# A change to a kernel

A Trainium2 kernel in Tile for eight cores. Each change is traced through the code before it is run; then its result is given, and at the end why.

## The inputs

From the reference program:

~~~python
kernel_name = 'mk_seq_postln_d1_jaxref_r8_d91f28'
~~~

The reference program's inputs, by name, type and shape, before any split over the cores:

~~~text
L0_attn_x: bfloat16 [8, 512, 256]
L0_attn_w_qkv: bfloat16 [256, 768]
L0_attn_w_out: bfloat16 [256, 256]
L0_ffn_gate_w: bfloat16 [16, 256]
L0_ffn_gate_b: bfloat16 [16]
L0_ffn_w1: bfloat16 [16, 176, 256]
L0_ffn_b1: bfloat16 [16, 176]
L0_ffn_w2: bfloat16 [16, 256, 176]
L0_ffn_b2: bfloat16 [16, 256]
L0_ffn_w3: bfloat16 [16, 176, 256]
L0_ffn_b3: bfloat16 [16, 176]
L0_ffn_ws1: bfloat16 [352, 256]
L0_ffn_bs1: bfloat16 [352]
L0_ffn_ws2: bfloat16 [256, 352]
L0_ffn_bs2: bfloat16 [256]
L0_ffn_ws3: bfloat16 [352, 256]
L0_ffn_bs3: bfloat16 [352]
~~~

## The kernel

This version passes the check below.

~~~python
import concourse.bass as bass
import concourse.tile as tile
from concourse import mybir
BF = mybir.dt.bfloat16
F32 = mybir.dt.float32
FH = mybir.dt.float16
AF = mybir.ActivationFunctionType
ALU = mybir.AluOpType
AX = mybir.AxisListType
NT = 25
def input_shard_spec():
    return {"L0_attn_x": (("core_a", "core_b", "hbm"), None, None)}
def kernel(tc, ins, outs):
    nc = tc.nc
    x2 = ins["L0_attn_x"][:, :, :].rearrange("a s d -> (a s) d")
    out = outs[0]
    PE, DVE, ACT, POOL, SP = nc.tensor, nc.vector, nc.scalar, nc.gpsimd, nc.sync
    with tc.sbuf_pool(name="const", bufs=1) as cp, tc.sbuf_pool(name="work", bufs=2) as wk, \
            tc.tile_pool(name="dr", bufs=1, space=bass.MemoryType.DRAM) as dp, \
            tc.psum_pool(name="ps", bufs=1) as ps:
        with tc.block(schedule_with_timeline_sim=True):
            xT = cp.tile([128, 2, 512], BF, name="xT")
            wq = cp.tile([128, 2, 768], BF, name="wq")
            SP.dma_start_transpose(out=xT[:], in_=x2)
            wqd = ins["L0_attn_w_qkv"][:, :].rearrange("(k p) c -> p k c", p=128)
            ACT.dma_start(out=wq[:, :, 0:512], in_=wqd[:, :, 0:512])
            ACT.dma_start(out=wq[:, :, 512:768], in_=wqd[:, :, 512:768])
            wo = cp.tile([128, 2, 256], BF, name="wo")
            ACT.dma_start(out=wo[:], in_=ins["L0_attn_w_out"][:, :].rearrange("(k p) c -> p k c", p=128))
            bn = cp.tile([128, 128], BF, name="bn")
            b2a = cp.tile([17, 256], BF, name="b2a")
            gb = cp.tile([128, 16], BF, name="gb")
            gwT = cp.tile([128, 2, 16], BF, name="gwT")
            w1T = cp.tile([128, 2, 3168], BF, name="w1T")
            w3T = cp.tile([128, 2, 3168], BF, name="w3T")
            w2T = cp.tile([128, NT, 2, 128], BF, name="w2T")
            w2n = [cp.tile([128, 3200], BF, name=f"w2n{i}") for i in range(2)]
            wz = cp.tile([128, 512], BF, name="wz")
            DVE.memset(wz[:], 0.0)
            DVE.memset(bn[:], 0.0)
            for dt in range(2):
                DVE.memset(w2n[dt][:, 3168:3200], 0.0)
            SP.dma_start_transpose(out=gwT[:], in_=ins["L0_ffn_gate_w"][:, :])
            SP.dma_start_transpose(out=w1T[:, :, 0:2816], in_=ins["L0_ffn_w1"][:, :, :].rearrange("e h d -> (e h) d"))
            SP.dma_start_transpose(out=w3T[:, :, 0:2816], in_=ins["L0_ffn_w3"][:, :, :].rearrange("e h d -> (e h) d"))
            SP.dma_start_transpose(out=w1T[:, :, 2816:3168], in_=ins["L0_ffn_ws1"][:, :])
            SP.dma_start_transpose(out=w3T[:, :, 2816:3168], in_=ins["L0_ffn_ws3"][:, :])
            for dt in range(2):
                ds = slice(dt * 128, dt * 128 + 128)
                SP.dma_start(out=w2n[dt][:, 2816:3168], in_=ins["L0_ffn_ws2"][ds, :])
                SP.dma_start(out=w2n[dt][:, 0:2816].rearrange("p (e h) -> p e h", e=16),
                             in_=ins["L0_ffn_w2"][:, ds, :].rearrange("e d h -> d e h"))
            SP.dma_start_transpose(out=w2T[:, :, 0, :], in_=w2n[0][:])
            pm = cp.tile([128, 2], F32, name="pm")
            pz = cp.tile([128, 4], F32, name="pz")
            POOL.memset(pz[:], 1.0)
            POOL.affine_select(pz[:], pz[:], [[-32, 4]], ALU.is_ge, 0.0, base=0, channel_multiplier=1)
            POOL.affine_select(pz[:], pz[:], [[32, 4]], ALU.is_ge, 0.0, base=15, channel_multiplier=-1)
            POOL.tensor_tensor(pz[:, 0:2], pz[:, 0:2], pz[:, 2:4], op=ALU.add)
            POOL.tensor_tensor(pm[:, 0:1], pz[:, 0:1], pz[:, 1:2], op=ALU.add)
            POOL.tensor_scalar(pm[:, 1:2], pm[:, 0:1], -1.0, 1.0, op0=ALU.mult, op1=ALU.add)
            ident = cp.tile([128, 128], BF, name="ident")
            POOL.memset(ident[:], 1.0)
            POOL.affine_select(ident[:], ident[:], [[1, 128]], ALU.is_equal, 0.0, base=0, channel_multiplier=-1)
            warm = cp.tile([128, 1], F32, name="warm")
            ACT.activation(warm[:], wz[:, 0:1], AF.Exp)
            mhalf = cp.tile([128, 2], F32, name="mhalf")
            POOL.memset(mhalf[:], -0.5)
            for r0, bm, bs in ((0, "L0_ffn_b1", "L0_ffn_bs1"), (32, "L0_ffn_b3", "L0_ffn_bs3")):
                POOL.dma_start(out=bn[r0:r0 + 22, :], in_=ins[bm][:, :].flatten().rearrange("(t p) -> t p", p=128))
                POOL.dma_start(out=bn[r0 + 22:r0 + 24, :], in_=ins[bs][0:256].rearrange("(t p) -> t p", p=128))
                POOL.dma_start(out=bn[r0 + 24:r0 + 25, 0:96], in_=ins[bs][256:352].rearrange("(t p) -> t p", p=96))
            POOL.dma_start(out=gb[:], in_=ins["L0_ffn_gate_b"][:].partition_broadcast(128))
            POOL.dma_start(out=b2a[0:16, :], in_=ins["L0_ffn_b2"][:, :])
            POOL.dma_start(out=b2a[16:17, :], in_=ins["L0_ffn_bs2"][:].rearrange("(o d) -> o d", o=1))
            cmask = cp.tile([128, 128], BF, name="cmask")
            POOL.memset(cmask[:], 0.0)
            POOL.affine_select(cmask[:], cmask[:], [[-1, 128]], ALU.is_ge, -1e30, base=0, channel_multiplier=1)
            idh = cp.tile([128, 128], FH, name="idh")
            idf = cp.tile([128, 128], F32, name="idf")
            def identities():
                DVE.tensor_scalar(gwT[:], gwT[:], 0.5, None, op0=ALU.mult)
                DVE.tensor_copy(idh[:], ident[:])
                DVE.tensor_copy(idf[:], ident[:])
            qT = [cp.tile([128, 2, 256], FH, name=f"qT{i}") for i in range(2)]
            kP = [[cp.tile([128, 2, 256], FH, name=f"kP{i}{par}") for par in range(2)] for i in range(2)]
            kT = [cp.tile([128, 8, 2, 256], FH, name=f"kT{i}") for i in range(2)]
            vaug = cp.tile([128, 4, 16, 17], FH, name="vaug")
            DVE.memset(vaug[:, :, :, 16:17], 1.0)
            chunks = [(0, 2), (2, 1), (3, 1)]
            NC = len(chunks)
            x1T = [cp.tile([128, 2, 128 * k], BF, name=f"x1T{c}") for c, (_, k) in enumerate(chunks)]
            cwT = [cp.tile([17, 128 * k], BF, name=f"cwT{c}") for c, (_, k) in enumerate(chunks)]
            cB = [cp.tile([128, 22, 128 * k], BF, name=f"cB{c}") for c, (_, k) in enumerate(chunks)]
            mine = [cp.tile([128, 256 * k + 2 * (c == 0)], BF, name=f"mine{c}") for c, (_, k) in enumerate(chunks)]
            every = [cp.tile([128, 8, 256 * k + 2 * (c == 0)], BF, name=f"every{c}") for c, (_, k) in enumerate(chunks)]
            bT = cp.tile([128, 64], F32, name="bT")
            ok = cp.tile([128, 4, 16], F32, name="ok")
            ones = cp.tile([128, 1], F32, name="ones")
            POOL.memset(ones[:], 1.0)
            bh = cp.tile([128, 32], F32, name="bh")
            def proj(p, hf, w0, lo, hi):
                for mt in range(2):
                    for k in range(2):
                        PE.matmul(p[:, mt, lo:hi], lhsT=wq[:, k, w0 + mt * 128:w0 + mt * 128 + 128],
                                  rhs=xT[:, k, hf * 256 + lo:hf * 256 + hi], start=(k == 0), stop=(k == 1), skip_group_check=True)
            def kq0():
                pk = ps.tile([128, 2, 256], F32, name="pk", tag="m")
                pq = ps.tile([128, 2, 256], F32, name="pq", tag="h", bufs=2)
                pk2 = ps.tile([128, 2, 256], F32, name="pk2", tag="o")
                pq2 = ps.tile([128, 2, 256], F32, name="pq2", tag="h", bufs=2)
                proj(pk, 0, 256, 0, 128)
                for par in range(2):
                    DVE.tensor_scalar(kP[0][par][:, :, 0:128], pk[:, :, 0:128], pm[:, par:par + 1], None, op0=ALU.mult)
                proj(pq, 0, 0, 0, 128)
                ACT.activation(qT[0][:, :, 0:128], pq[:, :, 0:128], AF.Copy)
                proj(pk2, 0, 256, 128, 256)
                proj(pq2, 0, 0, 128, 256)
                for par in range(2):
                    DVE.tensor_scalar(kP[0][par][:, :, 128:256], pk2[:, :, 128:256], pm[:, par:par + 1], None, op0=ALU.mult)
                ACT.activation(qT[0][:, :, 128:256], pq2[:, :, 128:256], AF.Copy)
            def slot(hf, r):
                rows = slice(r // 2 * 32, r // 2 * 32 + 32)
                DVE.tensor_copy(kT[hf][rows, r, :, :], kP[hf][r % 2][rows, :, :])
            def kq1():
                p = ps.tile([128, 2, 256], F32, name="pk", tag="m")
                proj(p, 1, 256, 0, 256)
                for par in range(2):
                    DVE.tensor_scalar(kP[1][par][:], p[:], pm[:, par:par + 1], None, op0=ALU.mult)
                p = ps.tile([128, 2, 256], F32, name="pq", tag="h", bufs=2)
                proj(p, 1, 0, 0, 256)
                DVE.tensor_copy(qT[1][:], p[:])
                for r in range(8):
                    slot(1, r)
            def vv(hf):
                p = ps.tile([128, 2, 256], F32, name="qv", tag="h", bufs=2)
                for s in range(2):
                    j = hf * 2 + s
                    for k in range(2):
                        PE.matmul(p[:, s, :], lhsT=xT[:, k, j * 128:j * 128 + 128], rhs=wq[:, k, 512:768],
                                  start=(k == 0), stop=(k == 1))
                DVE.tensor_copy(vaug[:, hf * 2:hf * 2 + 2, :, 0:16], p[:].rearrange("p s (h d) -> p s h d", d=16))
            def biases():
                bps = ps.tile([128, 64], BF, name="bps", tag="m")
                PE.transpose(bps[:], bn[0:64, :], ident[0:64, 0:64])
                DVE.tensor_copy(bT[:], bps[:])
                DVE.tensor_scalar(bh[:], bps[:, 0:32], 0.5, None, op0=ALU.mult)
            units = []
            for j in range(4):
                nh = (4, 2, 1, 1)[j]
                for a in range(8 // nh):
                    if j == 0:
                        units.append((j, [[8 * mt + 4 * a + 2 * s + par for mt in range(2) for par in range(2)] for s in range(2)]))
                    else:
                        units.append((j, [list(range(a * 2 * nh + s * nh, a * 2 * nh + s * nh + nh)) for s in range(2)]))
            def score(unit, sp):
                j, hs = unit
                w, nh = (j + 1) * 128, len(hs[0])
                st = sp.tile([128, 2, 512], F32, name="st", tag="st", bufs=2)
                if j == 0:
                    for gi in range(nh):
                        for s in range(2):
                            h = hs[s][gi]
                            r = (h % 8) // 2
                            PE.matmul(st[:, s, gi * 128:gi * 128 + 128], lhsT=kP[0][h % 2][r * 32:r * 32 + 32, h // 8, 0:128],
                                      rhs=qT[0][r * 32:r * 32 + 32, h // 8, 0:128], start=True, stop=True, tile_position=(r * 32, 0))
                for s in range(2 if j else 0):
                    for gi in range(nh):
                        for i in range(j + 1):
                            h = hs[s][gi]
                            c = gi * w + i * 128
                            PE.matmul(st[:, s, c:c + 128], lhsT=kT[i // 2][:, h % 8, h // 8, (i % 2) * 128:(i % 2) * 128 + 128],
                                      rhs=qT[j // 2][:, h // 8, (j % 2) * 128:(j % 2) * 128 + 128], start=True, stop=True)
                pt = wk.tile([128, 2, 512], FH, name="pt", bufs=4)
                lexp[0] = ACT.activation(pt[:, :, 0:nh * w], st[:, :, 0:nh * w], AF.Exp, scale=0.25)
                dv = pt[:, :, 0:nh * w].rearrange("p s (g w) -> p s g w", g=nh)[:, :, :, j * 128:j * 128 + 128]
                lsel[0] = POOL.affine_select(dv, dv, [[0, 2], [0, nh], [1, 128]], ALU.is_ge, 0.0, base=0, channel_multiplier=-1)
                return pt
            def values(unit, pt, ob):
                j, hs = unit
                o = ob[:, 0:272].rearrange("p (h d) -> p h d", d=17)
                w = (j + 1) * 128
                for s in range(2):
                    for gi, h in enumerate(hs[s]):
                        for i in range(j + 1):
                            c = gi * w + i * 128
                            PE.matmul(o[:, h, :], lhsT=pt[:, s, c:c + 128], rhs=vaug[:, i, h, :], start=(i == 0), stop=(i == j))
            def post(j, ob, check=True):
                o = ob[:, 0:272].rearrange("p (h d) -> p h d", d=17)
                rs = wk.tile([128, 16], F32, name="rs")
                DVE.reciprocal(rs[:], o[:, :, 16])
                att = wk.tile([128, 256], FH, name="att")
                DVE.tensor_tensor(att[:].rearrange("p (h d) -> p h d", d=16), o[:, :, 0:16],
                                  rs[:].unsqueeze(2).to_broadcast([128, 16, 16]), op=ALU.mult)
                if check:
                    lo = wk.tile([128, 16], F32, name="lo")
                    DVE.tensor_scalar(lo[:], o[:, :, 16], SUM_LO, None, op0=ALU.is_ge)
                    DVE.scalar_tensor_tensor(ok[:, j, :], o[:, :, 16], SUM_HI, lo[:], op0=ALU.is_le, op1=ALU.mult)
                    if j == 3:
                        okn = wk.tile([128, 1], F32, name="okn")
                        DVE.tensor_reduce(okn[:], ok[:].rearrange("p j h -> p (j h)"), axis=AX.X, op=ALU.add)
                        DVE.tensor_copy(mine[0][:, 512:514], okn[:].to_broadcast([128, 2]))
                c = max(i for i in range(NC) if chunks[i][0] <= j)
                tt = j - chunks[c][0]
                pt_ = ("m", "h", "m", "m")[j]
                tsl = slice(j * 128, j * 128 + 128)
                csl = slice(tt * 128, tt * 128 + 128)
                ap_ = ps.tile([128, 2, 128], FH, name="ap_", tag=pt_, bufs=1 + (pt_ == "h"))
                for k in range(2):
                    PE.transpose(ap_[:, k, :], att[:, k * 128:k * 128 + 128], idh[:])
                attT = wk.tile([128, 2, 128], FH, name="attT")
                DVE.tensor_copy(attT[:], ap_[:])
                r1 = ps.tile([128, 256], F32, name="r1", tag=pt_, bufs=1 + (pt_ == "h"))
                for k in range(2):
                    PE.matmul(r1[:, k * 128:k * 128 + 128], lhsT=xT[:, k, tsl], rhs=ident[:], start=(k == 0), stop=False,
                              skip_group_check=True)
                for k in range(2):
                    PE.matmul(r1[:], lhsT=attT[:, k, :], rhs=wo[:, k, :], start=False, stop=(k == 1), skip_group_check=True)
                st6 = wk.tile([128, 6], F32, name="st6")
                mv = wk.tile([128, 2], F32, name="mv")
                DVE.bn_stats(st6[:], r1[:])
                DVE.bn_aggr(mv[:], st6[:])
                DVE.tensor_scalar(mv[:, 1:2], mv[:, 1:2], 1e-5, None, op0=ALU.add)
                POOL.tensor_tensor(mv[:, 1:2], mv[:, 1:2], mhalf[:, 0:1], op=ALU.pow)
                x1 = wk.tile([128, 256], F32, name="x1")
                DVE.tensor_scalar(x1[:], r1[:], mv[:, 0:1], mv[:, 1:2], op0=ALU.subtract, op1=ALU.mult)
                xp = ps.tile([128, 2, 128], F32, name="xp", tag=pt_, bufs=1 + (pt_ == "h"))
                for k in range(2):
                    PE.transpose(xp[:, k, :], x1[:, k * 128:k * 128 + 128], idf[:])
                DVE.tensor_copy(x1T[c][:, :, csl], xp[:])
                xlo = wk.tile([128, 2, 128], BF, name="xlo")
                DVE.tensor_tensor(xlo[:], xp[:], x1T[c][:, :, csl], op=ALU.subtract)
                gs = ps.tile([128, 16], F32, name="gs", tag=pt_, bufs=1 + (pt_ == "h"))
                for k in range(2):
                    PE.matmul(gs[:], lhsT=x1T[c][:, k, csl], rhs=gwT[:, k, :], start=(k == 0), stop=False)
                for k in range(2):
                    PE.matmul(gs[:], lhsT=xlo[:, k, :], rhs=gwT[:, k, :], start=False, stop=(k == 1))
                gm = wk.tile([128, 1], F32, name="gm")
                DVE.tensor_reduce(gm[:], gs[:], axis=AX.X, op=ALU.max, negate=True)
                pr = wk.tile([128, 16], F32, name="pr")
                sm = wk.tile([128, 1], F32, name="sm")
                th = wk.tile([128, 16], F32, name="th")
                ACT.activation(th[:], gs[:], AF.Tanh, bias=gm[:])
                DVE.tensor_scalar(pr[:], th[:], -1.0, 1.0, op0=ALU.mult, op1=ALU.add)
                DVE.reciprocal(pr[:], pr[:])
                DVE.scalar_tensor_tensor(pr[:], th[:], 1.0, pr[:], op0=ALU.add, op1=ALU.mult, accum_out=sm[:])
                DVE.reciprocal(sm[:], sm[:])
                DVE.tensor_scalar(pr[:], pr[:], sm[:], None, op0=ALU.mult)
                bi = wk.tile([128, 16], F32, name="bi")
                DVE.tensor_tensor(bi[:], pr[:], gb[:], op=ALU.add)
                t8 = wk.tile([128, 8], F32, name="t8")
                DVE.max(out=t8[:], in_=bi[:])
                cw = wk.tile([128, 17], F32, name="cw")
                POOL.memset(cw[:, 16:17], 1.0)
                DVE.scalar_tensor_tensor(cw[:, 0:16], bi[:], t8[:, 5:6], pr[:], op0=ALU.is_ge, op1=ALU.mult)
                cps = ps.tile([17, 128], F32, name="cps", tag=pt_, bufs=1 + (pt_ == "h"))
                PE.transpose(cps[:], cw[:], idf[:])
                DVE.tensor_copy(cwT[c][:, tt * 128:tt * 128 + 128], cps[:])
                if tt == chunks[c][1] - 1:
                    spread(c, not check)
            def spread(c, again=False):
                W = 128 * chunks[c][1]
                cd = dp.tile([176, W], BF, name=f"cd{c}")
                SP.dma_start(out=cd[:].rearrange("(e m) s -> e m s", m=11),
                             in_=cwT[c][0:16, :].unsqueeze(1).to_broadcast([16, 11, W]))
                if c == 0 and not again:
                    SP.dma_start_transpose(out=w2T[:, :, 1, :], in_=w2n[1][:])
                for q in range(8):
                    SP.dma_start(out=cB[c][q * 16:q * 16 + 16, :, :],
                                 in_=cd[:].rearrange("(t q) s -> q t s", q=8)[q].partition_broadcast(16))
            order = [22, 23, 24] + list(range(22))
            ybank = {}
            def up(c, n, h, tanh):
                t = order[n]
                M = 96 if t == 24 else 128
                W = 128 * chunks[c][1]
                for s, wT in ((0, w1T), (1, w3T)):
                    for k in range(2):
                        PE.matmul(h[0:M, s, 0:W], lhsT=wT[:, k, t * 128:t * 128 + M], rhs=x1T[c][:, k, :],
                                  start=(k == 0), stop=(k == 1))
                g = wk.tile([128, 256], BF, name="g", bufs=14)
                a = wk.tile([128, 256], BF, name="a", bufs=4)
                u = g if t >= 22 else wk.tile([128, 256], BF, name="u", bufs=14)
                if tanh:
                    v = wk.tile([128, 256], BF, name="v", bufs=2)
                    ACT.activation(a[0:M, 0:W], h[0:M, 0, 0:W], AF.Tanh, bias=bh[0:M, t:t + 1], scale=0.5)
                    DVE.tensor_scalar(a[0:M, 0:W], a[0:M, 0:W], 0.5, 0.5, op0=ALU.mult, op1=ALU.add)
                    DVE.scalar_tensor_tensor(v[0:M, 0:W], h[0:M, 0, 0:W], bT[0:M, t:t + 1], a[0:M, 0:W], op0=ALU.add, op1=ALU.mult)
                    a = v
                else:
                    i_act = ACT.activation(a[0:M, 0:W], h[0:M, 0, 0:W], AF.Silu, bias=bT[0:M, t:t + 1])
                    if lexp[0] is not None:
                        tc.add_manual_dep(i_act.ins, lexp[0].ins.name, mybir.DependencyInfo(
                            mybir.DependencyClass.NoSync, mybir.DependencyReason.DATA), reason="act table")
                        lexp[0] = None
                DVE.scalar_tensor_tensor(u[0:M, 0:W], h[0:M, 1, 0:W], bT[0:M, 32 + t:33 + t], a[0:M, 0:W], op0=ALU.add, op1=ALU.mult)
                if t < 22:
                    (POOL if n % 2 else DVE).tensor_tensor(g[:, 0:W], u[:, 0:W], cB[c][:, t, :], op=ALU.mult)
                return (c, n, t, M, g)
            def down(c, n, t, M, g):
                K = chunks[c][1]
                if n == 0:
                    ybank[c] = (ypool[0] if c % 2 == 0 else ps).tile([128, 512], F32, name="y", tag="yo"[c % 2])
                y = ybank[c][:].rearrange("p (t d) -> p t d", t=2)
                if n == 0:
                    for tt in range(K):
                        ts = slice(tt * 128, tt * 128 + 128)
                        PE.matmul(y[:, tt, :], lhsT=cwT[c][:, ts], rhs=b2a[:], start=(tt == 0), stop=False, skip_group_check=True)
                        for k in range(2):
                            PE.matmul(y[:, tt, k * 128:k * 128 + 128], lhsT=x1T[c][:, k, ts], rhs=ident[:], start=False, stop=False,
                                      skip_group_check=True)
                for tt in range(K):
                    PE.matmul(y[:, tt, :], lhsT=g[0:M, tt * 128:tt * 128 + 128],
                              rhs=w2T[0:M, t, :, :].rearrange("p a b -> p (a b)"), start=False, stop=(n == NT - 1),
                              skip_group_check=True)
                if n < NT - 1:
                    return
                mv = wk.tile([128, 2, 2], F32, name="mvb")
                for tt in range(K):
                    st6 = wk.tile([128, 6], F32, name="st6b")
                    DVE.bn_stats(st6[:], y[:, tt, :])
                    DVE.bn_aggr(mv[:, tt, :], st6[:])
                DVE.tensor_scalar(mv[:, 0:K, 1], mv[:, 0:K, 1], 1e-5, None, op0=ALU.add)
                POOL.tensor_tensor(mv[:, 0:K, 1], mv[:, 0:K, 1], mhalf[:, 0:K], op=ALU.pow)
                for tt in range(K):
                    DVE.tensor_scalar(mine[c][:, tt * 256:tt * 256 + 256], y[:, tt, :], mv[:, tt, 0:1], mv[:, tt, 1:2], op0=ALU.subtract, op1=ALU.mult)
            SUM_LO, SUM_HI = 2.0 ** -9, 60000.0
            grp = [list(range(8))]
            def attention_max(j, xp):
                o = ps.tile([128, 512], F32, name="o", tag="o")
                w = (j + 1) * 128
                for h in range(16):
                    mt = h // 8
                    sn = xp.tile([128, 512], F32, name="sn", tag="sn", bufs=2)
                    for i in range(j + 1):
                        PE.matmul(sn[:, i * 128:i * 128 + 128], lhsT=qT[j // 2][:, mt, (j % 2) * 128:(j % 2) * 128 + 128],
                                  rhs=kT[i // 2][:, h % 8, mt, (i % 2) * 128:(i % 2) * 128 + 128], start=True, stop=(i < j))
                    PE.matmul(sn[:, j * 128:w], lhsT=ident[:], rhs=cmask[:], start=False, stop=True)
                    nm = wk.tile([128, 1], F32, name="nm")
                    DVE.tensor_reduce(nm[:], sn[:, 0:w], axis=AX.X, op=ALU.max, negate=True)
                    DVE.tensor_scalar(nm[:], nm[:], 0.25, None, op0=ALU.mult)
                    pt = wk.tile([128, 2, 512], FH, name="pt", bufs=4)
                    ACT.activation(pt[:, 0, 0:w], sn[:, 0:w], AF.Exp, scale=0.25, bias=nm[:])
                    tp = xp.tile([128, 512], FH, name="tp", tag="tp")
                    for i in range(j + 1):
                        PE.transpose(tp[:, i * 128:i * 128 + 128], pt[:, 0, i * 128:i * 128 + 128], idh[:])
                    DVE.tensor_copy(pt[:, 1, 0:w], tp[:, 0:w])
                    for i in range(j + 1):
                        PE.matmul(o[:, h * 17:h * 17 + 17], lhsT=pt[:, 1, i * 128:i * 128 + 128], rhs=vaug[:, i, h, :],
                                  start=(i == 0), stop=(i == j))
                return o
            def redo_with_max():
                with tc.psum_pool(name="xp", bufs=1) as xp:
                    for j in range(4):
                        post(j, attention_max(j, xp), check=False)
                    lexp[0] = None
                    ypool[0] = xp
                    for c in range(NC):
                        for n in range(NT):
                            down(*up(c, n, ps.tile([128, 2, 256], F32, name="h", tag="h", bufs=2), False))
                        send(c)
            def send(c):
                with tc.collective(replica_groups=grp, shared_outs=[every[c][:]], sems=1) as cc:
                    (recv,) = cc.sems
                    inc = cc.remote_dma_broadcast_einops(every[c][:], mine[c][:], remote_sem=recv,
                                                         repeat="R p f -> S p R f")
                    cc.wait_inc(recv, inc, acquire=[every[c][:]])
                t0, K = chunks[c]
                for tt in range(K):
                    for e, r in ((SP, 0), (ACT if c == NC - 1 else SP, 4)):
                        e.dma_start(out=out[r:r + 4, (t0 + tt) * 128:(t0 + tt) * 128 + 128, :].rearrange("r p d -> p r d"),
                                    in_=every[c][:, r:r + 4, tt * 256:tt * 256 + 256])
            lsel, lexp, ypool = [None], [None], [None]
            pend, o, gq = [], None, []
            todo = [(c, n) for c in range(NC) for n in range(NT)]
            UP0, TANH, SCOREP, POSTP = 10, 6, 0, 200
            def flush():
                nonlocal o
                unit, pt = pend.pop(0)
                if o is None:
                    o = ps.tile([128, 512], F32, name="o", tag="o")
                values(unit, pt, o)
                if not pend or pend[0][0][0] != unit[0]:
                    with tc.high_priority(offset=POSTP):
                        post(unit[0], o)
                    o = None
            sp_order = tc.manual_schedule(engines={mybir.EngineType.SP})
            sp_order.__enter__()
            with tc.psum_pool(name="sp", bufs=1) as sp:
                with tc.manual_schedule(engines={mybir.EngineType.PE, mybir.EngineType.DVE}):
                    wp = ps.tile([128, 512], F32, name="wp", tag="o")
                    for _ in range(7):
                        PE.matmul(wp[:], lhsT=wz[:, 0:128], rhs=wz[:], start=True, stop=True)
                    DVE.memset(kT[0][:], 0.0)
                    DVE.tensor_copy(kT[1][:], kT[0][:])
                    kq0()
                    for n in range(2):
                        pend.append((units[n], score(units[n], sp)))
                    for r in range(8):
                        slot(0, r)
                    vv(0)
                    pend.append((units[2], score(units[2], sp)))
                    identities()
                flush()
                for n, unit in enumerate(units):
                    if n < 3:
                        continue
                    with tc.high_priority(offset=SCOREP):
                        pend.append((unit, score(unit, sp)))
                    if n == 3:
                        kq1()
                    if n == 4:
                        vv(1)
                    if n == 5:
                        biases()
                    if len(pend) > 2:
                        flush()
                    if n >= UP0 and n - UP0 < TANH:
                        c, m = todo.pop(0)
                        gq.append(up(c, m, ps.tile([128, 2, 256], F32, name="h", tag="h", bufs=2), True))
            while pend:
                flush()
            tc.hold_ready_signals(grp, lsel[0].ins)
            with tc.psum_pool(name="hp", bufs=1) as hp:
                i = 0
                ypool[0] = hp
                while todo:
                    c, m = todo.pop(0)
                    if i % 5 < 3:
                        h = hp.tile([128, 2, 256], F32, name="h2", tag="h2", bufs=3)
                    else:
                        h = ps.tile([128, 2, 256], F32, name="h", tag="h", bufs=2)
                    gq.append(up(c, m, h, c == 0 and m < TANH))
                    i += 1
                    for _ in range(2):
                        if len(gq) > 3:
                            q = gq.pop(0)
                            down(*q)
                            if q[1] == NT - 1:
                                send(q[0])
                for q in gq:
                    down(*q)
                send(NC - 1)
                nok = wk.tile([128, 1], F32, name="nok")
                DVE.tensor_reduce(nok[:], every[0][:, :, 512], axis=AX.X, op=ALU.add)
                tot = ps.tile([1, 1], F32, name="tot", tag="m")
                PE.matmul(tot[:], lhsT=nok[:], rhs=ones[:], start=True, stop=True)
                toti = cp.tile([1, 1], mybir.dt.int32, name="toti")
                DVE.tensor_copy(toti[:], tot[:])
        good = nc.values_load(toti[0:1, 0:1], min_val=0, max_val=65536)
        with tc.If(good < 65536):
            redo_with_max()
        sp_order.__exit__(None, None, None)
~~~

## The check

Each version is built for the chip and then run in the instruction-level simulator with its race detector on. The run must end, and the outputs must be finite and agree with the reference within bounds. A version can fail by a data race, a semaphore race, a deadlock, NaN or inf, wrong values, a read of memory that it has not written, or a refusal by the build. The simulator fills memory that was never written with NaN and refuses most reads of bytes that still belong to an earlier tile. Tile gives a tile its slot at its first write; tiles of one tag take their slots in the order in which the code first writes them, while other ready work may be reordered; a deadlock over slots is found when the kernel is built.

## Change 1, to the kernel above

~~~diff
--- before.py
+++ after.py
@@ -220,8 +220,7 @@
                 mv = wk.tile([128, 2], F32, name="mv")
                 DVE.bn_stats(st6[:], r1[:])
                 DVE.bn_aggr(mv[:], st6[:])
-                DVE.tensor_scalar(mv[:, 1:2], mv[:, 1:2], 1e-5, None, op0=ALU.add)
-                POOL.tensor_tensor(mv[:, 1:2], mv[:, 1:2], mhalf[:, 0:1], op=ALU.pow)
+                POOL.scalar_tensor_tensor(mv[:, 1:2], mv[:, 1:2], 1e-5, mhalf[:, 0:1], op0=ALU.add, op1=ALU.pow)
                 x1 = wk.tile([128, 256], F32, name="x1")
                 DVE.tensor_scalar(x1[:], r1[:], mv[:, 0:1], mv[:, 1:2], op0=ALU.subtract, op1=ALU.mult)
                 xp = ps.tile([128, 2, 128], F32, name="xp", tag=pt_, bufs=1 + (pt_ == "h"))
@@ -320,8 +319,13 @@
                     st6 = wk.tile([128, 6], F32, name="st6b")
                     DVE.bn_stats(st6[:], y[:, tt, :])
                     DVE.bn_aggr(mv[:, tt, :], st6[:])
-                DVE.tensor_scalar(mv[:, 0:K, 1], mv[:, 0:K, 1], 1e-5, None, op0=ALU.add)
-                POOL.tensor_tensor(mv[:, 0:K, 1], mv[:, 0:K, 1], mhalf[:, 0:K], op=ALU.pow)
+                POOL.scalar_tensor_tensor(mv[:, 0:K, 1], mv[:, 0:K, 1], 1e-5, mhalf[:, 0:K], op0=ALU.add, op1=ALU.pow)
+                if c == NC - 1:
+                    yc = wk.tile([128, 256], F32, name="yc")
+                    DVE.tensor_scalar(yc[:], y[:, 0, :], mv[:, 0, 0:1], None, op0=ALU.subtract)
+                    DVE.tensor_scalar(mine[c][:, 0:128], yc[:, 0:128], mv[:, 0, 1:2], None, op0=ALU.mult)
+                    ACT.activation(mine[c][:, 128:256], yc[:, 128:256], AF.Copy, scale=mv[:, 0, 1:2])
+                    return
                 for tt in range(K):
                     DVE.tensor_scalar(mine[c][:, tt * 256:tt * 256 + 256], y[:, tt, :], mv[:, tt, 0:1], mv[:, tt, 1:2], op0=ALU.subtract, op1=ALU.mult)
             SUM_LO, SUM_HI = 2.0 ** -9, 60000.0
~~~

### Trace

1. The diff, in order.
   - Hunk 1, in `post`: the DVE add of 1e-5 and the POOL pow become one `POOL.scalar_tensor_tensor(mv[:, 1:2], mv[:, 1:2], 1e-5, mhalf[:, 0:1], op0=ALU.add, op1=ALU.pow)`. It touches `mv` [128,2] F32 and `mhalf` [128,2] F32, both in SBUF.
   - Hunk 2a, in `down`: the same fusion on `mv[:, 0:K, 1]` with `mhalf[:, 0:K]`.
   - Hunk 2b, in `down`: for `c == NC - 1`, a new tile `yc` [128,256] F32 (tag yc, bufs 2) and three writes (DVE subtract, DVE mult, ACT Copy with a pointer scale), then `return`.

2. Formula. Does the fused form keep its meaning? It computes (in0 op0 scalar) op1 in1 = (var + 1e-5) ** (-0.5). `POOL.memset(mhalf[:], -0.5)` supplies in1. The old pair did the same in two instructions, so the value is the same up to rounding.

3. Legality on the engine. Is `scalar_tensor_tensor` allowed on POOL? The operands are SBUF, so the no-PSUM rule for GpSimd is met. Before the change POOL issues `tensor_tensor` with `ALU.pow` and `tensor_scalar` with mult/add, so pow and two-op forms each exist on that engine. The kernel's other `scalar_tensor_tensor` calls are all on DVE. The Trainium skill does not say whether the Pool engine takes this opcode; it names `scalar_tensor_tensor` only among Vector instructions in the quadrant check. This stays open as a build risk.

4. Shapes. In `post`, all operands are [128,1]. In `down`, K = 2 for c = 0: `mv[:, 0:2, 1]` is [128,2] with step 2, and `mhalf[:, 0:2]` is [128,2]. K = 1 for c = 1 and 2: [128,1] against [128,1]. The immediate 1e-5 is a plain float. The in-place output has exactly the input's pattern, so each element is read before it is written at the same address.

5. Ordering of `mv`. Does losing the DVE add remove an ordering? `bn_aggr` on DVE writes `mv`; POOL now reads it directly, and Tile tracks that RAW across engines and places the semaphore. The later DVE `x1` reads `mv[:, 1:2]` after POOL, again a tracked RAW. `mv[:, 0:1]` is not written by POOL. In `down`, both `bn_aggr` calls (tt 0 and 1) precede the POOL instruction, and both are inside its dependency.

6. The c = 2 branch. `chunks[2] = (3, 1)`, K = 1, W = 128. `mine[2]` has 256*1 + 0 = 256 columns. The subtract reads `y[:, 0, :]`, 256 columns of the PSUM tile y; for c = 2, c % 2 == 0, so the bank comes from `ypool[0]` with tag "y". All 256 columns were written by the matmuls with tt = 0. `yc` gets 256 columns, columns 0:128 go to `mine` by DVE and 128:256 by ACT. The two halves are disjoint and together cover 256, all that `send(2)` broadcasts.

7. Does the early `return` skip work? Only the `for tt in range(K)` loop follows it, and for K = 1 the branch replaces its sole trip. (y − mean) · rstd is formed with an F32 intermediate, as in the fused form. For c = 0, column 512:514 of `mine` is untouched.

8. The ACT operand: `ACT.activation(..., AF.Copy, scale=mv[:, 0, 1:2])`. Is a pointer scale legal with Copy? The Trainium skill's ScalarE page says scale and bias may be immediates or [128,1] per-partition operands; its table page adds that Copy (id 128) gets its own operand handling in the back end, without forbidding this. No tensor bias is passed. The existing Copy calls in `kq0` pass neither. `mv[:, 0, 1:2]` is [128,1] F32. Copy is filler in every set, so it should need no table switch.

9. Ordering of the last writes. ACT reads `yc` from DVE and `mv` from POOL, both tracked. `send(2)` reads `mine[2]` after two writers on two engines; `remote_dma_broadcast_einops(every[c][:], mine[c][:], ...)` is traced after both, so Tile waits on both. On the redo path, `mine[2]` is rewritten after the first send's read, a WAR over the same tile that now has an ACT writer as well as DVE. It lies inside `tc.If`, after `good`, and Tile tracks that too.

10. Slots and deadlock. `yc` has bufs 2 and is written once on the main path and once in redo; each use ends with its readers. SBUF grows 2 × 1 KiB per partition. The total, roughly: w1T+w3T 25,344; w2T 12,800; w2n 12,800; cB 44 × 512 = 22,528; mine+every near 18.5 KB; kT 16,384; g+u 14,336; pt 8,192; small tiles and the rest some 30 KB. That is near 160 KB against about 208 KiB, so space holds. ACT in `manual_schedule` is not listed, only SP, PE and DVE, so the new ACT instruction is free to be placed.

11. Weighing. Data flow, coverage, shapes and ordering close. The riskiest new access is ACT's write of `mine[c][:, 128:256]`, closed by tracked dependencies into `send`. What remains is whether the builder takes `scalar_tensor_tensor` with pow on POOL; were it refused, that would be met first, at build. The forecast is a pass, with the build refusal as the alternative.

Verdict before the run: it passes the check (chance of passing: 76 in 100).

### Result

The version was refused by the build.

~~~text
ValueError: I-366: Engine Pool is invalid for TensorScalarPtr instruction. Must be DVE. A scalar_tensor_tensor runs only on the Vector engine (DVE), and the compiler refuses the program. Use nc.vector.scalar_tensor_tensor
~~~

## Trying a fix

Step 3 left this open as a build risk. I-366 refuses engine Pool for a `scalar_tensor_tensor`, built as TensorScalarPtr, and names no line. The change wrote two such calls, in `post` and `down`. Each needs a form Pool takes: `tensor_scalar`, with -0.5 as second immediate.

~~~diff
--- before.py
+++ after.py
@@ -221,5 +221,5 @@
                 DVE.bn_stats(st6[:], r1[:])
                 DVE.bn_aggr(mv[:], st6[:])
-                POOL.scalar_tensor_tensor(mv[:, 1:2], mv[:, 1:2], 1e-5, mhalf[:, 0:1], op0=ALU.add, op1=ALU.pow)
+                POOL.tensor_scalar(mv[:, 1:2], mv[:, 1:2], 1e-5, -0.5, op0=ALU.add, op1=ALU.pow)
                 x1 = wk.tile([128, 256], F32, name="x1")
                 DVE.tensor_scalar(x1[:], r1[:], mv[:, 0:1], mv[:, 1:2], op0=ALU.subtract, op1=ALU.mult)
@@ -320,5 +320,5 @@
                     DVE.bn_stats(st6[:], y[:, tt, :])
                     DVE.bn_aggr(mv[:, tt, :], st6[:])
-                POOL.scalar_tensor_tensor(mv[:, 0:K, 1], mv[:, 0:K, 1], 1e-5, mhalf[:, 0:K], op0=ALU.add, op1=ALU.pow)
+                POOL.tensor_scalar(mv[:, 0:K, 1], mv[:, 0:K, 1], 1e-5, -0.5, op0=ALU.add, op1=ALU.pow)
                 if c == NC - 1:
                     yc = wk.tile([128, 256], F32, name="yc")
~~~

Both refused calls are gone, and each add and power stays one Pool instruction with the same value, since `mhalf` held only -0.5. The kernel already builds a two-immediate `POOL.tensor_scalar` for `pm`. New risks are `ALU.pow` in that form on Pool, and the now unread `mhalf`, though `warm` is likewise written and never read. The refusal may have hidden a fault in the ACT Copy with a pointer scale. A pass is likely. Chance of passing: 85 in 100.

The patched version was refused by the build.

~~~text
AssertionError: tensor_scalar on nc.gpsimd: op0=add and op1=pow must each be one of bypass, add, subtract, mult, max, min, is_equal, is_gt, is_ge, is_le, is_lt, the Pool engine's TENSOR_SCALAR op set (neuron-cc: NCC_IXCG966 "Instruction engine check failed (Pool)"; a bit-vector op pair is a Vector-engine-only form there, NCC_IBIR766). not_equal and the bit-vector ops run on nc.vector.tensor_scalar; divide, pow, mod and abs_max on neither engine's tensor_scalar
~~~

### A second try, on top of the first

The first fault is gone: no message names `scalar_tensor_tensor`. The patch fell short, because it put the power into a form that does not have it. The assertion lists the eleven ops of Pool's `tensor_scalar`; `op0=add` is among them, `op1=pow` is not, and it adds that pow runs on neither engine's `tensor_scalar`. Both patched calls, in `post` and in `down`, carry `op1=ALU.pow`, so both need mending. The form known to build is the original `POOL.tensor_tensor` against `mhalf`, which has one op and no scalar, so the 1e-5 needs its own instruction. A repair must split the pair again. Placing the add on Pool, just before the power, keeps the change's aim of having no DVE instruction between `bn_aggr` and the power; the split branch for `c == NC - 1` stays.

~~~diff
--- before.py
+++ after.py
@@ -221,5 +221,6 @@
                 DVE.bn_stats(st6[:], r1[:])
                 DVE.bn_aggr(mv[:], st6[:])
-                POOL.tensor_scalar(mv[:, 1:2], mv[:, 1:2], 1e-5, -0.5, op0=ALU.add, op1=ALU.pow)
+                POOL.tensor_scalar(mv[:, 1:2], mv[:, 1:2], 1e-5, None, op0=ALU.add)
+                POOL.tensor_tensor(mv[:, 1:2], mv[:, 1:2], mhalf[:, 0:1], op=ALU.pow)
                 x1 = wk.tile([128, 256], F32, name="x1")
                 DVE.tensor_scalar(x1[:], r1[:], mv[:, 0:1], mv[:, 1:2], op0=ALU.subtract, op1=ALU.mult)
@@ -320,5 +321,6 @@
                     DVE.bn_stats(st6[:], y[:, tt, :])
                     DVE.bn_aggr(mv[:, tt, :], st6[:])
-                POOL.tensor_scalar(mv[:, 0:K, 1], mv[:, 0:K, 1], 1e-5, -0.5, op0=ALU.add, op1=ALU.pow)
+                POOL.tensor_scalar(mv[:, 0:K, 1], mv[:, 0:K, 1], 1e-5, None, op0=ALU.add)
+                POOL.tensor_tensor(mv[:, 0:K, 1], mv[:, 0:K, 1], mhalf[:, 0:K], op=ALU.pow)
                 if c == NC - 1:
                     yc = wk.tile([128, 256], F32, name="yc")
~~~

The add is in the printed Pool set, and the power is back in the call that the passing kernel built. The two Pool instructions share one start partition and Tile tracks the write and read of `mv` between them, so values and order hold. Pool gains two instruction sites and no tile is added. What remains is the ACT Copy with a pointer scale, which these refusals may have hidden; its operands are in SBUF and ordered, so the risk is small. Chance of passing: 91 in 100.

The patched version passed the check.

The run confirms that the add on Pool, the power in `POOL.tensor_tensor` and the `yc` branch pass together; the patched version was not run on a chip. It cures the fault for the check and gives up the one-instruction form at both sites. The first cause's "Each needs a form Pool takes: `tensor_scalar`" is false for the power. "A repair must split the pair again" is unproven: no run tried `DVE.scalar_tensor_tensor` with `ALU.pow`.

## Why change 1 failed

The rule that decides the case comes from the first message: a `scalar_tensor_tensor` runs only on the Vector engine, whatever its shapes, values and ordering. The passing kernel kept to it, for it issued every `scalar_tensor_tensor` from DVE, and its `POOL` compute lines held `tensor_tensor`, `tensor_scalar`, memsets and `affine_select`.

The second message gives a further rule: an engine that takes an instruction does not thereby take every ALU operation in it. The power is outside `tensor_scalar` on both engines, while Pool's `tensor_tensor` takes it, as the original lines showed.

On a chip. The build refuses this version, so no program exists and nothing reaches a chip.

The trace in hindsight. Step 3 reached the right line and stopped short. It noted that "The kernel's other `scalar_tensor_tensor` calls are all on DVE" and left legality as a build risk; step 11 then forecast a pass over that open question. The assumption was that pow and two-op forms on Pool, seen in `tensor_tensor` and `tensor_scalar`, carry over to another opcode. The printed code did not prove the rule, but it gave no example of this opcode on Pool, and the Trainium skill lists `scalar_tensor_tensor` with Vector instructions. An unproved opcode on a new engine, certain to be met at build, should have outweighed the rest.

The first try made the same kind of assumption: it took the two-immediate `POOL.tensor_scalar` for `pm`, which has mult and add, as support for a power there.

Step 10 holds: its named items sum to about 131 KB, or about 161 KB with its 30 KB for the rest, which agrees with its "near 160 KB". Steps 6 to 9 on the `yc` branch agree with the pass of the patched version, which keeps that branch.

To carry over. When a change fuses two instructions or moves an opcode to another engine, check that this engine takes that opcode, and takes each ALU operation in that opcode. `scalar_tensor_tensor` belongs to the Vector engine only, and `pow` in `tensor_tensor` on Pool does not make it legal in `tensor_scalar`.
